# A change to a kernel

A Trainium2 kernel in raw Bass. Each change is traced through the code before it is run; then its result is given, and at the end why.

## The inputs

The reference program's inputs, by name, type and shape:

~~~text
x: float32 [8, 128, 256]
ctx_512: float32 [8, 128, 64]
L0_attn_Wq: float32 [256, 256]
L0_attn_bq: float32 [256]
L0_attn_Wk: float32 [256, 256]
L0_attn_bk: float32 [256]
L0_attn_Wv: float32 [256, 256]
L0_attn_bv: float32 [256]
L0_attn_Wo: float32 [256, 256]
L0_attn_bo: float32 [256]
L0_ffn_gate_w: float32 [8, 256]
L0_ffn_W: float32 [256, 256]
L0_ffn_atoms: float32 [64, 2048]
L0_ffn_expert_atom_weights: float32 [8, 64]
L0_ffn_importance: float32 [8, 2048]
L0_ffn_mask_idx: int32 [2048]
L1_attn_Wq: float32 [256, 256]
L1_attn_Wk: float32 [64, 256]
L1_attn_Wv: float32 [64, 256]
L1_attn_Wo: float32 [256, 256]
L1_xattn_Wq: float32 [256, 256]
L1_xattn_Wkv_expand: float32 [512, 64]
L1_xattn_Wout: float32 [256, 256]
L1_ffn_gate_w: float32 [256, 32]
L1_ffn_w_gate: float32 [32, 256, 176]
L1_ffn_w_up: float32 [32, 256, 176]
L1_ffn_w_down: float32 [32, 176, 256]
L1_ffn_sw_gate: float32 [256, 352]
L1_ffn_sw_up: float32 [256, 352]
L1_ffn_sw_down: float32 [352, 256]
~~~

## The kernel

This version passes the check below. Parts that the changes do not touch are left out, as marked.

~~~python
from contextlib import ExitStack
import numpy as np
import concourse.bass as bass
from concourse import mybir
F32 = mybir.dt.float32
F32R = mybir.dt.float32r
BF16 = mybir.dt.bfloat16
I32 = mybir.dt.int32
U32 = mybir.dt.uint32
ALU = mybir.AluOpType
ACT = mybir.ActivationFunctionType
AX = mybir.AxisListType
B, S, D = 8, 128, 256
KT = D // 128
CTX = 64
EPS = 1e-5
MASKED = -1e30
E0, ATOMS, NS = 8, 64, 2048
# ... lines 19 to 23 left out
LOW = 18
# ... lines 25 to 34 left out
        self.name, self.causal, self.scale = name, causal, scale
        self.wide = wide
        self.own_kv, self.project, self.rope, self.bias, self.out = own_kv, project, rope, bias, out
# ... lines 38 to 57 left out
def wait_apart(T, eng, sem, value):
    eng.wait_ge(sem, value)
    eng.sem_inc(T.passed, 1)
# ... lines 61 to 63 left out
    def sem(self, name):
        self.sems.append(self.nc.alloc_semaphore(f"{self.prefix}_{name}"))
        return self.sems[-1]
# ... lines 67 to 72 left out
def attention(nc, cfgs, T, F):
    V = B * len(cfgs)
    FFN_AT, FFN_HOSTS = 2 * B, B // 2
    STEPS = 11
    own = [cfgs[v // B] for v in range(V)]
    n = [cfg.pairs for cfg in own]
    before = [sum(n[:v]) for v in range(V + 1)]
    place = [v if v < FFN_AT else v + FFN_HOSTS for v in range(V)]
    at_place = {p: v for v, p in enumerate(place)}
    def unit(w):
        return at_place.get(w, -1)
    def has(v):
# ... lines 85 to 90 stand in the diff
        return sum(kind(own[u]) for u in range(v + 1))
    projected = lambda cfg: cfg.project
# ... lines 93 to 97 left out
    with Stage(nc, "at") as stage, ExitStack() as ctx:
        sem = stage.sem
# ... lines 100 to 123 left out
        att_ready = sem("att_ready")
# ... lines 125 to 128 left out
        res_done = sem("res_done")
        stat_done = sem("stat_done")
        aggr_done = sem("aggr_done")
# ... lines 132 to 142 stand in the diff
        v = sem("v")
        eaw_done = sem("eaw_done")
        eaw_on_pe = sem("eaw_on_pe")
# ... lines 146 to 149 left out
        m_ready = sem("m_ready")
# ... lines 151 to 153 left out
        base_used = sem("base_used")
        pair_done = sem("pair_done")
        added = sem("added")
        f_step = sem("f_step")
        f_stat = sem("f_stat")
        f_normed = sem("f_normed")
        weight_exp = sem("weight_exp")
        f_var_done = sem("f_var_done")
        f_rstd_done = sem("f_rstd_done")
# ... lines 163 to 172 stand in the diff
            if c == hosted(w) - 1 and has(soon):
                return soon, 0
# ... lines 175 to 185 left out
            return (T.vaug_wide if own[v].wide else T.vaug)[v % 3]
        @block.sync
# ... lines 188 to 193 stand in the diff
            for j in range(KT):
                sp.dma_start(F.table[j * 128 * 256:(j + 1) * 128 * 256, :].rearrange("(p r) e -> p (r e)", p=128),
                             F.m_re[:, j, :]).then_inc(zeroed, 16)
            later = later_loads(T.arrays, T)
            for dst, src in later:
# ... lines 199 to 210 stand in the diff
                if not (has(m) and own[m].project):
                    return
                if m > 0:
                    pe.wait_ge(q_ready, m)
# ... lines 215 to 220 stand in the diff
                    pe.wait_ge(ln_done, m - B + 1)
                pe.sem_inc(T.passed, 1)
                for j in range(KT):
                    last = pe.transpose(PA[:, j * 128:(j + 1) * 128], T.x_all[:, m % B, j * 128:(j + 1) * 128], T.ident[:])
# ... lines 225 to 254 left out
            def project_v(m):
# ... lines 256 to 258 left out
                if m == 0:
                    pe.wait_ge(second_loaded, 16 * len(second))
# ... lines 261 to 282 left out
            def scores(v, c, u, r):
                j = 2 * (c % 2) + u
                rows = slice(32 * j, 32 * j + 32)
                first = r == 0 and not own[v].causal
# ... lines 287 to 351 left out
            def transpose_maxima(m):
# ... lines 353 to 356 left out
                pe.transpose(PB[:, 0:128], T.nm[:, :].bitcast(F32), T.ident[:]).then_inc(nmt_done, 1)
            def values(pair):
# ... lines 359 to 363 left out
                if c == 0:
                    pe.wait_ge(v_ready, v + 1)
                    if v > 0:
                        pe.wait_ge(att_ready, v)
                for r in range(2):
                    for x in range(4):
                        if cfg.wide:
                            u, kv, slot, first = x // 2, 8 * r + 4 * c + x, 2 * r + x % 2, c == 0 and r == 0
                            quarter, at = kv % 4, kv // 4
                        else:
                            u, kv, slot, first = r, 4 * (c % 2) + 2 * r + c // 2, x, c == 0 and r == 0
# ... lines 375 to 385 left out
            def transpose_att(m):
                if not (has(m) and own[m].out):
                    return
# ... lines 389 to 396 stand in the diff
            def project_out(m):
                if not (has(m) and own[m].out):
                    return
                pe.wait_ge(at_copied, nth(m, with_out))
                for j in range(KT):
# ... lines 402 to 413 stand in the diff
                if t == 0:
                    pe.wait_ge(v, 12)
                pe.wait_ge(eq_ready, t + 1)
                for u in range(ST):
                    last = pe.matmul(M[:, u * 24:(u + 1) * 24], F.eq[t % EQ][:, u * 128:(u + 1) * 128],
                                     F.w3[:, t, :], start=(t == 0 and u == 0), stop=(t == ST - 1), skip_group_check=True)
                last.then_inc(eq_used, 1)
            def ffn_transpose(t):
# ... lines 422 to 424 left out
                if t > 0:
                    pe.wait_ge(base_used, t)
# ... lines 427 to 439 left out
            def ffn_pair(t, q):
                p = 4 * t + q
# ... lines 442 to 451 stand in the diff
                t = tile_of(w, c)
                if w == FFN_AT - 1 and c == 2:
                    ffn_transpose(0)
                elif w == FFN_AT - 1 and c == 3:
# ... lines 456 to 464 left out
            for w, c, count in hosts:
# ... lines 466 to 490 left out
                else:
                    values(previous(w, c))
# ... lines 493 to 502 stand in the diff
                if not (has(m) and own[m].project):
                    return
                act.wait_ge(xt_done, nth(m, projected))
                last = act.activation(T.xT[:, 0:256], PA[:, 0:256], ACT.Copy)
# ... lines 507 to 534 left out
            def exponentials(pair):
# ... lines 536 to 541 left out
                for u in range(2):
                    act.wait_ge(st_done, 2 * t + u + 1)
                    act.activation(T.pt[2 * (t % 2) + u][:, :], STB[u][:, :], ACT.Exp, scale=own[v].scale).then_inc(exp_done, 1)
            def copy_pv(m):
# ... lines 546 to 548 left out
                act.activation(T.pvs[:, :], PV[:, :], ACT.Copy).then_inc(pvs_copied, 1)
# ... lines 550 to 554 left out
            def copy_att(m):
# ... lines 556 to 558 left out
                act.activation(T.atT[:], M[:, 0:256], ACT.Copy).then_inc(at_copied, 1)
            def ffn_xt(t):
# ... lines 561 to 563 left out
                if t == 0:
                    act.wait_ge(m_ready, 2)
# ... lines 566 to 589 stand in the diff
                    copy_pv(unit(w - 1))
                    copy_v(unit(w + 2), (ATTN1, CROSS0, CROSS1))
                elif count == 2:
# ... lines 593 to 602 left out
                elif c == 2:
                    copy_att(unit(w - 1))
# ... lines 605 to 610 stand in the diff
                if not has(m) or own[m] is not ATTN1:
# ... lines 612 to 614 left out
                src = PA[:, 0:320].rearrange("p (h e) -> p h e", e=d)
# ... lines 616 to 619 left out
                dve.tensor_tensor(a, src, cos, ALU.mult).then_inc(rope_a, 1)
                for lo in (0, half):
                    sin = T.rope[:, 8 + lo:8 + lo + half].unsqueeze(1).broadcast_to([128, 40, half])
                    dve.tensor_tensor(r[:, :, lo:lo + half], src[:, :, half - lo:d - lo], sin, ALU.mult).then_inc(rope_a, 1)
                dve.wait_ge(rope_a, (m - FFN_AT + 1) * 3)
# ... lines 625 to 627 left out
                dve.tensor_tensor(out, T.rope_a[:, :].rearrange("p (g j z) -> p g j z", g=5, j=4),
                                  T.rope_b[:, :].rearrange("p (g j z) -> p g j z", g=5, j=4), ALU.add).then_inc(staged, 1)
            def queries(m):
# ... lines 631 to 633 left out
                dve.tensor_tensor(T.qT[m % 3][:, 0:256].rearrange("p (a q) -> p a q", a=2), PA[:, 0:256].rearrange("p (a q) -> p a q", a=2),
                                  T.b_q[:].unsqueeze(2).broadcast_to([128, 2, 128]), ALU.add).then_inc(q_ready, 1)
            def keys(m, wide):
                if not has(m) or own[m].wide != wide:
                    return
                if not wide:
                    dve.wait_ge(t2_done, nth(m, narrow))
                    dve.tensor_tensor(T.kk[m % 3][:, 0:256].rearrange("p (e k) -> p e k", e=2), PB[:, 0:128].unsqueeze(1).broadcast_to([128, 2, 128]),
                                      T.kinds[:, 2:4].unsqueeze(2).broadcast_to([128, 2, 128]), ALU.mult).then_inc(k_ready, 1)
# ... lines 643 to 651 left out
                else:
                    shape = [128, 2, 2, 128]
                    dve.tensor_tensor(out, k.unsqueeze(2).broadcast_to(shape), T.kinds[:, 0:2].unsqueeze(1).unsqueeze(3).broadcast_to(shape),
                                      ALU.mult).then_inc(k_ready, 1)
            def value_rows(m):
                if not has(m) or own[m] is not ATTN0:
# ... lines 658 to 663 stand in the diff
                if not pair:
# ... lines 665 to 671 left out
            def split_maxima(m):
# ... lines 673 to 681 left out
                dve.tensor_tensor(nm[:, :, heads:2 * heads], T.nmf[m % 2][:, :, 0:heads], nm[:, :, 0:heads].bitcast(F32), ALU.subtract).then_inc(nm_split, 1)
            def normalise(m):
# ... lines 684 to 699 left out
                if m > 0:
                    if own[m - 1].out:
                        dve.wait_ge(at_done, nth(m - 1, with_out))
                    else:
                        dve.wait_ge(res_done, m)
                dve.tensor_tensor(att, pv[..., 0:d], rec.unsqueeze(len(shape) - 1).broadcast_to(shape), ALU.mult).then_inc(att_ready, 1)
            def residual(m):
                if not has(m):
                    return
                x = T.x_all[:, m % B, :]
                if m > 0:
# ... lines 711 to 716 stand in the diff
                    dve.wait_ge(out_done, nth(m, with_out))
                    dve.tensor_tensor(T.res[:], M[:, 0:256], x, ALU.add).then_inc(res_done, 1)
                else:
                    dve.wait_ge(att_ready, m + 1)
                    dve.tensor_tensor(T.res[:], T.att[:], x, ALU.add).then_inc(res_done, 1)
                dve.wait_ge(res_done, m + 1)
                dve.bn_stats(T.stats[:], T.res[:]).then_inc(stat_done, 1)
                wait_apart(T, dve, stat_done, m + 1)
                dve.bn_aggr(T.mv[:], T.stats[:]).then_inc(aggr_done, 1)
                dve.wait_ge(aggr_done, m + 1)
                dve.tensor_scalar(T.vare[:], T.mv[:, 1:2], EPS, None, ALU.add).then_inc(var_done, 1)
            def norm(m):
# ... lines 729 to 731 left out
                dve.tensor_scalar(T.x_all[:, m % B, :], T.res[:], T.mv[:, 0:1], T.rstd[:], ALU.subtract, ALU.mult).then_inc(ln_done, 1)
            def choose(t):
                def after(k):
                    dve.wait_ge(f_step, t * STEPS + k)
                dve.wait_ge(base_done, t + 1)
                dve.tensor_scalar(F.logit[:], M[:, 256:264], -50.0, 50.0, ALU.max, ALU.min).then_inc(f_step, 1)
                wait_apart(T, dve, f_step, t * STEPS + 1)
                dve.max(F.top[:], F.logit[:]).then_inc(f_step, 1)
                after(2)
                dve.tensor_tensor(F.wdiff[:], F.top[:, 1:2], F.top[:, 0:1], ALU.subtract).then_inc(f_step, 1)
                dve.max_index(F.topi[:], F.top[:], F.logit[:]).then_inc(f_step, 1)
                after(4)
                dve.tensor_copy(F.topf[:], F.topi[:]).then_inc(f_step, 1)
                dve.wait_ge(weight_exp, t + 1)
                dve.tensor_scalar(F.p1[:], F.wexp[:], 1.0, None, ALU.add).then_inc(f_step, 1)
                after(6)
# ... lines 748 to 779 stand in the diff
                if w == FFN_AT - 1 and c in (1, 2):
                    dve.wait_ge(table_back, 16 * KT)
                    j = c - 1
                    dve.tensor_copy(F.m[:, j, :, :], F.m_re[:, j, :].rearrange("p (r e) -> p e r", e=E0)).then_inc(m_ready, 1)
                elif t is not None and c % 2 == 0:
# ... lines 785 to 798 stand in the diff
                    ffn_norm(B - 1)
            def equal_places(t):
                if t == 0:
                    dve.wait_ge(columns_ready, 2)
                if t >= EQ:
                    dve.wait_ge(eq_used, t - EQ + 1)
                dve.tensor_scalar(F.eq[t % EQ][:], F.idx16, F.col_f[:, t:t + 1], None, ALU.is_equal).then_inc(eq_ready, 1)
            def atom_weights():
                dve.wait_ge(sparse_loaded, 16 * len(sparse))
# ... lines 808 to 819 stand in the diff
                dve.reciprocal(F.imp[:], F.imp[:]).then_inc(v, 1)
# ... lines 821 to 827 stand in the diff
                    dve.wait_ge(v, steps)
                    dve.tensor_copy(F.w3[:, :, part * 8:(part + 1) * 8], imp).then_inc(v, 1)
                    steps += 1
                    if part < 2:
                        dve.wait_ge(v, steps)
                        dve.tensor_tensor(imp, imp, F.w3[:, :, part * 8:(part + 1) * 8], ALU.subtract).then_inc(v, 1)
                        steps += 1
            def entry_sums():
                dve.tensor_scalar(F.pos_hi[:], F.idx_col[:], D - 1, 8, ALU.bitwise_and, ALU.logical_shift_left).then_inc(v, 1)
# ... lines 837 to 839 left out
                dve.wait_ge(eq_used, ST)
                c = M[:, 0:ST * 24].rearrange("p (t s e) -> p t s e", s=3, e=E0)
                dve.tensor_copy(F.sum8[:], c[:, :, 2, :]).then_inc(v, 1)
                for part, n in ((1, 16), (0, 17)):
                    dve.wait_ge(v, n)
                    dve.tensor_tensor(F.sum8[:], c[:, :, part, :], F.sum8[:], ALU.add).then_inc(v, 1)
# ... lines 846 to 848 left out
            dve.wait_ge(first_loaded, 16 * len(first))
            dve.tensor_copy(T.ident_bf[:], T.ident[:])
            dve.tensor_tensor(T.b_k[:], T.b_kk[:].unsqueeze(1).broadcast_to([128, 2, 2]), T.kinds[:, 0:2].unsqueeze(2).broadcast_to([128, 2, 2]), ALU.mult).then_inc(b_k_ready, 1)
            dve.tensor_copy(T.sel[:], T.rounds[:].unsqueeze(2).broadcast_to([128, 12, 128]))
            for i, m in enumerate((T.mask_qk, T.mask_kq)):
# ... lines 854 to 860 stand in the diff
                    split_maxima(unit(w + 1))
                if c == 0:
                    norm(unit(w - 2))
                    rope(unit(w + 2))
# ... lines 865 to 873 left out
                    value_rows(unit(w + 2))
# ... lines 875 to 887 stand in the diff
        @block.gpsimd
        def _(pool):
            def stage_qk(m):
                if not has(m) or own[m] is not CROSS0:
# ... lines 892 to 901 left out
            def rstd(m):
# ... lines 903 to 905 left out
                if m > 0:
# ... lines 907 to 921 stand in the diff
                pool.memset(T.vaug[i][:], 0.0).then_inc(v_cleared, 1)
# ... lines 923 to 930 left out
            pool.memset(T.wd[64:128, UNITS - LOW:, :, :].rearrange("p u j n -> p (u j n)"), 0.0).then_inc(T.low_cleared, 1)
            pool.wait_ge(T.low_cleared, 1)
# ... lines 933 to 941 stand in the diff
                if t is not None and c % 2 == 1:
                    pool.wait_ge(f_var_done, t + 1)
                    pool.tensor_tensor(F.rstd[:], F.vare[:], T.half[:], ALU.pow).then_inc(f_rstd_done, 1)
# ... lines 945 to 956 left out
def flat(x_all, t):
    return x_all[:, bass.ds(t, 1), :].rearrange("p a c -> p (a c)")
def ktiles(w):
    return w.rearrange("(k p) n -> p k n", p=128)
# ... lines 961 to 972 stand in the diff
            (F.atoms[:], a["L0_ffn_atoms"]), (F.idx_row[:], broadcast(a["L0_ffn_mask_idx"]))]
def later_loads(a, T):
    return [(T.rope[:], a["rope"]), (T.a1_wqkv[:, :, 0:256], ktiles(a["L1_attn_Wq"])), (T.a1_wqkv[:, :, 256:320], ktiles(a["L1_attn_Wk"])),
            (T.a1_wqkv[:, :, 320:384], ktiles(a["L1_attn_Wv"])), (T.a1_wo[:], ktiles(a["L1_attn_Wo"])),
# ... lines 977 to 981 left out
def route(nc, a, T, G, banks):
    with Stage(nc, "r") as stage, ExitStack() as ctx:
        sem = stage.sem
# ... lines 985 to 994 left out
        placed = sem("placed")
# ... lines 996 to 1009 left out
        def _(pool):
            def add_share(t):
# ... lines 1012 to 1014 left out
                pool.tensor_tensor(T.x_all[:, t, :], T.x_all[:, t, :], G.share[t % 2][:], ALU.add).then_inc(shared, 1)
            pool.memset(T.wd[64:128, 0:UNITS - LOW, :, :].rearrange("p u j n -> p (u j n)"), 0.0).then_inc(T.high_cleared, 1)
# ... lines 1017 to 1128 left out
        def _(dve):
# ... lines 1130 to 1174 left out
            src = 0
            for shift in (1, 2, 4, 8, 16):
                then(dve.tensor_tensor(G.upto[1 - src][:, 16:48], G.upto[src][:, 16:48], G.upto[src][:, 16 - shift:48 - shift], ALU.add))
                src = 1 - src
# ... lines 1179 to 1220 left out
def load_units(a, T, units, eng, sem):
    lo, hi = max(units.start - 2, 0), units.stop - 2
    at, end = lo + 2, hi + 2
    count = 2 * KT + hi - lo
    for u in range(units.start, 2):
        m = slice(u * MI, (u + 1) * MI)
        eng.dma_start(T.wgu[:, u, :, 0:MI], ktiles(a["L1_ffn_sw_gate"][:, m])).then_inc(sem, 16)
        eng.dma_start(T.wgu[:, u, :, MI:2 * MI], ktiles(a["L1_ffn_sw_up"][:, m])).then_inc(sem, 16)
        eng.dma_start(T.wd[0:MH, UNITS - 1 - u, :, :], a["L1_ffn_sw_down"][m, :].rearrange("(j p) n -> p j n", p=MH)).then_inc(sem, 16)
        count += 3
    for j in range(KT):
        rows = slice(j * 128, (j + 1) * 128)
        eng.dma_start(T.wgu[:, at:end, j, 0:MI], a["L1_ffn_w_gate"][lo:hi, rows, :].rearrange("e p m -> p e m")).then_inc(sem, 16)
        eng.dma_start(T.wgu[:, at:end, j, MI:2 * MI], a["L1_ffn_w_up"][lo:hi, rows, :].rearrange("e p m -> p e m")).then_inc(sem, 16)
    for e in range(lo, hi):
        eng.dma_start(T.wd[0:MH, UNITS - 3 - e, :, :], a["L1_ffn_w_down"][e].rearrange("(j p) n -> p j n", p=MH)).then_inc(sem, 16)
    return 16 * count
def experts(nc, a, T, G, banks):
    with Stage(nc, "e") as stage, ExitStack() as ctx:
        sem = stage.sem
# ... lines 1241 to 1379 left out
def combine(nc, T, G, out):
    with Stage(nc, "c") as stage, ExitStack() as ctx:
        sem = stage.sem
# ... lines 1383 to 1399 left out
        def _(sp):
            for t in range(0, B, 2):
                sp.dma_start(G.y[:, t, :, :], entries[t]).then_inc(loaded[t], 16)
            for t in range(B):
                sp.wait_ge(res, sums + B + 1 + t + 1)
                sp.dma_start(out[t, :, :], T.x_all[:, t, :]).then_inc(stored, 16)
            sp.wait_ge(stored, 16 * B)
        @block.vector
        def _(dve):
            done = 0
            for pair in range(B // 2):
                for k in range(TOP):
                    for t in (2 * pair, 2 * pair + 1):
# ... lines 1413 to 1416 left out
                        dve.scalar_tensor_tensor(T.x_all[:, t, :], G.y[:, t, k, :], G.w[:, t, k:k + 1], T.x_all[:, t, :],
                                                 ALU.mult, ALU.add).then_inc(res, 1)
                        done += 1
            for t in range(B):
                dve.wait_ge(res, sums)
                dve.bn_stats(G.stats[:, t, :], T.x_all[:, t, :]).then_inc(stat, 1)
            for t in range(B):
                dve.wait_ge(stat, t + 1)
                dve.bn_aggr(G.mv[:, t, :], G.stats[:, t, :]).then_inc(res, 1)
            dve.wait_ge(res, sums + B)
            dve.tensor_scalar(G.vare[:], G.mv[:, :, 1], EPS, None, ALU.add).then_inc(res, 1)
            dve.wait_ge(rstd_done, 1)
            for t in range(B):
                dve.tensor_scalar(T.x_all[:, t, :], T.x_all[:, t, :], G.mv[:, t, 0:1], G.rstd[:, t:t + 1],
                                  ALU.subtract, ALU.mult).then_inc(res, 1)
def decoder(nc, a, out):
    with ExitStack() as ctx:
        T, F, G = Tensors(), Tensors(), Tensors()
        banks = [ctx.enter_context(nc.psum_tensor(f"bank{i}", [128, 512], F32)) for i in range(8)]
        T.SB, T.STB, T.PV, T.PA, T.PB, T.M = banks[0:2], banks[2:4], banks[4], banks[5], banks[6], banks[7]
# ... lines 1437 to 1439 left out
        keep = Memory(nc, start, end - weights)
        units = Memory(nc, end - weights, end)
        T.wgu = units("wgu", [128, UNITS, KT, 2 * MI])
# ... lines 1443 to 1449 stand in the diff
        T.row, T.columns_bf = keep("row", [128, 2]), keep("columns_bf", [128, 128], BF16)
        T.spare = keep("spare", [128, SLOTS])
        T.before_bf, T.ones_bf = keep("before_bf", [128, 128], BF16), keep("ones_bf", [128, 128], BF16)
        T.f1_gate = keep("f1_gate", [128, KT, E1])
        T.rstd, T.vare = keep("rstd", [128, 1]), keep("vare", [128, 1])
        T.stats, T.mv = keep("stats", [128, 6]), keep("mv", [128, 2])
        kept = keep.at
        BF, first = BF16, keep.at
        G.xT = keep("g_xT", [128, B, D])
# ... lines 1459 to 1464 left out
        keep.at = onehots_end = max(keep.at, onehots.at)
# ... lines 1466 to 1469 left out
        G.before, G.tied = keep("g_before", [128, B, GROUPS, GROUPS]), keep("g_tied", [128, B, GROUPS, GROUPS])
        G.top, G.topi, G.topf = keep("g_top", [128, B, 8]), keep("g_topi", [128, B, 8], U32), keep("g_topf", [128, B, 8])
# ... lines 1472 to 1482 left out
        G.stats, G.mv = keep("g_stats", [128, B, 6]), keep("g_mv", [128, B, 2])
        G.vare, G.rstd = keep("g_vare", [128, B]), keep("g_rstd", [128, B])
# ... lines 1485 to 1492 left out
        G.out_rows = nc.dram_tensor("out_rows", [(ENTRIES + SLOTS) * 128, D], F32).ap()
        shared_start = middle - (UNITS - LOW) * KT * 2 * MI * 4
        shared_end = middle + (UNITS - LOW) * 2 * D * 4
# ... lines 1496 to 1507 stand in the diff
        T.wo = {"a0": T.a0_wo, "a1": T.a1_wo, "x1": T.x1_wo}
        T.f0_wg = early("f0_wg", [128, KT, 264])
        T.nm, T.nmf = at("nm", [128, 128], F32R), [at(f"nmf{i}", [128, 4, 8]) for i in range(2)]
        T.qT, T.kk = ([at(f"{n}{i}", [128, 512]) for i in range(3)] for n in ("qT", "kk"))
        T.nm1 = at("nm1", [128, 128], F32R)
        T.qs = [at(f"qs{i}", [128, 5, 128]) for i in range(2)]
        T.pt = [at(f"pt{i}", [128, 512]) for i in range(4)]
        T.vaug_wide = [at(f"vaug_wide{i}", [128, 16 * COL]) for i in range(3)]
        T.vaug = [at(f"vaug{i}", [128, 2 * (4 * COL + COL // 2)]) for i in range(3)]
        T.pvs = at("pvs", [128, 512])
        T.xT = at("xT", [128, 384])
        T.att, T.atT, T.rec, T.res, T.xb = at("att", [128, D]), at("atT", [128, D]), at("rec", [128, 32]), at("res", [128, D]), at("xb", [128, D])
        ST = NS // 128
        F.table = nc.dram_tensor("sparse_table", [D * D, E0], F32).ap()
        F.m = at("f_m", [128, KT, E0, D])
        own = Memory(nc, at.at, shared_end)
# ... lines 1524 to 1533 stand in the diff
        F.eaw, F.eawmax, F.eawsum = ff("f_eaw", [E0, ATOMS]), ff("f_eawmax", [E0, 1]), ff("f_eawsum", [E0, 1])
        F.atoms, F.eawT, F.imp = ff("f_atoms", [ATOMS, NS]), ff("f_eawT", [ATOMS, E0]), ff("f_imp", [128, ST * E0])
        F.idx_row, F.idx_col = ff("f_idx_row", [128, NS], I32), ff("f_idx_col", [128, ST], I32)
        F.col_f, F.pos_hi, F.w3 = ff("f_col_f", [128, ST]), ff("f_pos_hi", [128, ST], I32), ff("f_w3", [128, ST, 3 * E0], BF16)
        F.idx16 = ff("f_idx16", [128, NS // 2], U32)[:].bitcast(mybir.dt.uint16)
        F.eq = [ff(f"f_eq{i}", [128, NS], BF16) for i in range(EQ)]
        F.pos, F.sum8 = early("f_pos", [128, ST], I32), early("f_sum8", [128, ST, E0])
        T.arrays = a
        T.passed, T.later_loaded, T.low_loaded, T.low_cleared, T.high_loaded, T.high_cleared = (
            ctx.enter_context(nc.semaphore(n)) for n in ("passed", "later_loaded", "low_loaded", "low_cleared", "high_loaded", "high_cleared"))
# ... lines 1544 to 1547 left out
def constants():
    q, k = np.arange(128)[:, None], np.arange(128)[None, :]
    masks = np.concatenate([np.where(k > q, MASKED, 0.0), np.where(q > k, MASKED, 0.0)], 1).astype(np.float32)
    row = np.arange(128)[:, None] % 32
    kinds = np.concatenate([row // 16 == np.arange(2), row // 8 == np.arange(2)], 1).astype(np.float32)
    wide, narrow = np.arange(4), np.arange(8)
    rounds = np.concatenate([(row < 8) & (row % 4 == wide), (row < 16) & (row % 8 == narrow)], 1).astype(np.float32)
# ... lines 1555 to 1557 left out
    rope = np.concatenate([cos, cos, -sin, sin], 1).astype(np.float32)
# ... lines 1559 to 1568 left out
def layout(inputs):
# ... lines 1570 to 1573 left out
    for name in ("L0_attn_bq", "L0_attn_bk"):
        a[name] = a[name].reshape(2, 128).T
    a["importance"] = a.pop("L0_ffn_importance").reshape(E0, NS // 128, 128).transpose(2, 1, 0).reshape(128, -1)
# ... lines 1577 to 1582 stand in the diff
    from concourse.bass_utils import run_bass_kernel_spmd
    nc = bacc.Bacc("TRN2", target_bir_lowering=False, num_devices=1)
    arrays = {f"in_{k}": v for k, v in layout(inputs).items()}
# ... lines 1586 to 1589 left out
~~~

## The check

Each version is built for the chip and then run in the instruction-level simulator with its race detector on. The run must end, and the outputs must be finite and agree with the reference within bounds. A version can fail by a data race, a semaphore race, a deadlock, NaN or inf, wrong values, a read of memory that it has not written, or a refusal by the build. The simulator fills memory that was never written with NaN and refuses most reads of bytes that still belong to an earlier tile.

## Change 1, to the kernel above

~~~diff
--- before.py
+++ after.py
@@ -85,6 +85,12 @@
         return 0 <= v < V
     def hosted(w):
         return max([n[unit(p)] for p in (w, w + 1) if p in at_place] or [n[0] if w < 0 else 4])
+    def expert_bank(t, q):
+        return T.STB[q % 2] if t == 0 else (T.PV, T.STB[0], T.STB[1])[(4 * (t - 1) + q) % 3]
+    def emptied(t, q):
+        if t == 0:
+            return 2 * (q - 1)
+        return 2 * (4 * t + q - 2)
     def tile_of(w, c):
         return 2 * (w - FFN_AT) + c // 2 if FFN_AT <= w < FFN_AT + FFN_HOSTS else None
     def nth(v, kind):
@@ -132,11 +138,12 @@
         var_done = sem("var_done")
         rstd_done = sem("rstd_done")
         ln_done = sem("ln_done")
-        placed = sem("placed")
+        placed = [sem(f"placed{i}") for i in range(4)]
         rope_a = sem("rope_a")
         table_back = sem("table_back")
         first_loaded = sem("first_loaded")
         second_loaded = sem("second_loaded")
+        third_loaded = sem("third_loaded")
         sparse_loaded = sem("sparse_loaded")
         cleared = sem("cleared")
         zeroed = sem("zeroed")
@@ -163,10 +170,12 @@
         block = ctx.enter_context(nc.Block())
         PA, PB, M, PV = T.PA, T.PB, T.M, T.PV
         ST = NS // 128
-        EARLY = {(-2, 1): range(0, 5), (-1, 0): range(5, 10), (-1, 1): range(10, 16)}
-        EARLY_PE = {(-1, 0): range(0, 5), (-1, 1): range(5, 10), (0, 0): range(10, 16)}
-        first, second, sparse = first_loads(T.arrays, T), second_loads(T.arrays, T), sparse_loads(T.arrays, F)
+        VALUES_AT, EQUAL_AT = B + 1, B + 2
+        first, second, third = first_loads(T.arrays, T), second_loads(T.arrays, T), third_loads(T.arrays, T)
+        sparse = sparse_loads(T.arrays, F)
         sparse_done = 18
+        def cycle(w, c):
+            return 4 * (w - EQUAL_AT) + c
         SB, STB = T.SB, T.STB
         def s_pair(w, c):
             nxt, soon = unit(w + 1), unit(w + 2)
@@ -188,6 +197,8 @@
         def _(sp):
             for dst, src in first:
                 sp.dma_start(dst, src).then_inc(first_loaded, 16)
+            for dst, src in third:
+                sp.dma_start(dst, src).then_inc(third_loaded, 16)
             for dst, src in sparse:
                 sp.dma_start(dst, src).then_inc(sparse_loaded, 16)
             sp.wait_ge(cleared, 1)
@@ -199,12 +210,12 @@
                 sp.dma_start(dst, src).then_inc(T.later_loaded, 16)
             T.later_count = 16 * len(later)
             sp.wait_ge(T.low_cleared, 1)
-            sp.wait_ge(v, sparse_done)
-            T.low_count = load_units(T.arrays, T, range(LOW), sp, T.low_loaded)
-            sp.wait_ge(placed, NS // 128 * 16)
+            for t in range(4):
+                sp.wait_ge(placed[t], ST // 4 * 16)
             for j in range(KT):
                 sp.dma_start(F.m_re[:, j, :], F.table[j * 128 * 256:(j + 1) * 128 * 256, :]
                              .rearrange("(p r) e -> p (r e)", p=128)).then_inc(table_back, 16)
+            T.low_count = load_units(T.arrays, T, range(LOW), sp, T.low_loaded)
         @block.tensor
         def _(pe):
             def transpose_x(m):
@@ -215,6 +226,8 @@
                     pe.wait_ge(v_ready, m)
                 else:
                     pe.wait_ge(first_loaded, 16 * len(first))
+                if m == 1:
+                    pe.wait_ge(third_loaded, 16 * len(third))
                 if own[m] is ATTN1:
                     pe.wait_ge(f_normed, m - FFN_AT + 1)
                 elif m >= B:
@@ -389,8 +402,6 @@
                 pe.wait_ge(att_ready, m + 1)
                 if m > 0:
                     pe.wait_ge(res_done, m)
-                else:
-                    pe.wait_ge(v, sparse_done)
                 for j in range(KT):
                     last = pe.transpose(M[:, j * 128:(j + 1) * 128], T.att[:, j * 128:(j + 1) * 128], T.ident[:])
                 last.then_inc(at_done, 1)
@@ -402,12 +413,14 @@
                     last = pe.matmul(M[:, 0:256], T.atT[:, j * 128:(j + 1) * 128], T.wo[own[m].name][:, j, :],
                                      start=(j == 0), stop=(j == KT - 1))
                 last.then_inc(out_done, 1)
+            def transpose_atoms():
+                pe.wait_ge(res_done, B)
+                pe.wait_ge(v, 3)
+                pe.transpose(M[0:ATOMS, 384:384 + E0], F.eaw[:], T.ident[0:E0, 0:E0]).then_inc(eaw_on_pe, 1)
             def expert_atoms():
-                pe.wait_ge(v, 3)
-                pe.transpose(PV[0:ATOMS, 128:128 + E0], F.eaw[:], T.ident[0:E0, 0:E0]).then_inc(eaw_on_pe, 1)
                 pe.wait_ge(v, 4)
                 for t in range(ST):
-                    last = pe.matmul(PV[:, t * E0:(t + 1) * E0], F.atoms[:, t * 128:(t + 1) * 128], F.eawT[:],
+                    last = pe.matmul(M[:, 384 + t * E0:384 + (t + 1) * E0], F.atoms[:, t * 128:(t + 1) * 128], F.eawT[:],
                                      start=True, stop=True)
                 last.then_inc(eaw_on_pe, 1)
             def add_equal(t):
@@ -442,10 +455,12 @@
                 if p == 0:
                     pe.wait_ge(exp_done, 2 * before[FFN_AT])
                     pe.wait_ge(m_ready, 2)
-                if p >= 2:
-                    pe.wait_ge(added, 2 * (p - 1))
+                if p == 4:
+                    pe.wait_ge(att_ready, FFN_AT)
+                elif p >= 2:
+                    pe.wait_ge(added, emptied(t, q))
                 for j in range(KT):
-                    last = pe.matmul(STB[q % 2][:, :], F.xT[t % 2][:, j * 128:(j + 1) * 128], F.m[:, j, 2 * q:2 * q + 2, :],
+                    last = pe.matmul(expert_bank(t, q)[:, :], F.xT[t % 2][:, j * 128:(j + 1) * 128], F.m[:, j, 2 * q:2 * q + 2, :],
                                      start=(j == 0), stop=(j == KT - 1))
                 last.then_inc(pair_done, 1)
             def ffn(w, c):
@@ -493,10 +508,13 @@
                     transpose_maxima(unit(w + 1))
                     transpose_x(unit(w + 3))
                 ffn(w, c)
-                if (w, c) == (-2, 0):
+                if (w, c) == (VALUES_AT, 0):
+                    transpose_atoms()
+                if (w, c) == (VALUES_AT, 2):
                     expert_atoms()
-                for t in EARLY_PE.get((w, c), ()):
-                    add_equal(t)
+                for t in (2 * cycle(w, c) - 2, 2 * cycle(w, c) - 1):
+                    if 0 <= t < ST:
+                        add_equal(t)
         @block.scalar
         def _(act):
             def copy_xt(m):
@@ -566,24 +584,25 @@
                 if t >= 2:
                     act.wait_ge(pair_done, 4 * t - 4)
                 act.activation(F.xT[t % 2][:], M[:, 0:256], ACT.Copy).then_inc(f_xt_copied, 1)
+            def ffn_weight(t):
+                if t == B:
+                    return
+                act.wait_ge(f_step, t * STEPS + 3)
+                act.activation(F.wexp[:], F.wdiff[:], ACT.Exp).then_inc(weight_exp, 1)
             def ffn(w, c):
                 t = tile_of(w, c)
                 if w == FFN_AT - 1 and c == 3:
                     ffn_xt(0)
-                elif t is not None and c % 2 == 0:
-                    act.wait_ge(f_step, t * STEPS + 3)
-                    act.activation(F.wexp[:], F.wdiff[:], ACT.Exp).then_inc(weight_exp, 1)
-                elif t is not None:
+                elif t == 0 and c == 0:
+                    ffn_weight(0)
+                elif t is not None and c % 2 == 1:
                     ffn_xt(t + 1)
+                    ffn_weight(t + 1)
             for dst, src in second:
                 act.dma_start(dst, src).then_inc(second_loaded, 16)
             for w, c, count in hosts:
                 exponentials(t_pair(w, c))
                 ffn(w, c)
-                if (w, c) == (-2, 0):
-                    act.wait_ge(v, 1)
-                    act.activation(F.eaw[:], F.eaw[:], ACT.Exp, bias=F.eawmax[:], accum_out=F.eawsum[:]).then_inc(eaw_done, 1)
-                    act.activation(F.imp[:], F.imp[:], ACT.Exp, scale=-1.0).then_inc(eaw_done, 1)
                 if count == 2 and c == 0:
                     copy_q(unit(w + 2), True)
                     copy_q(unit(w + 2), False)
@@ -605,6 +624,10 @@
                 else:
                     copy_maxima(unit(w + 1))
                     copy_xt(unit(w + 3))
+                if (w, c) == (4, 1):
+                    act.wait_ge(v, 1)
+                    act.activation(F.eaw[:], F.eaw[:], ACT.Exp, bias=F.eawmax[:], accum_out=F.eawsum[:]).then_inc(eaw_done, 1)
+                    act.activation(F.imp[:], F.imp[:], ACT.Exp, scale=-1.0).then_inc(eaw_done, 1)
         @block.vector
         def _(dve):
             def rope(m):
@@ -658,6 +681,8 @@
                     return
                 if m < 3:
                     dve.wait_ge(v_ones, 6)
+                if m == 0:
+                    dve.wait_ge(second_loaded, 16 * len(second))
                 dve.wait_ge(vproj_done, m + 1)
                 dve.tensor_tensor(own[m].values(vaug(m))[..., 0:own[m].d], own[m].kv_heads(PA[:, 0:256]), own[m].kv_heads(T.b_v[:]), ALU.add).then_inc(v_ready, 1)
             def maxima(pair):
@@ -711,6 +736,8 @@
                     wait_apart(T, dve, ln_done, m)
                 if own[m].out:
                     if own[m].bias:
+                        if m == 0:
+                            dve.wait_ge(third_loaded, 16 * len(third))
                         dve.tensor_tensor(T.xb[:], x, T.b_o[:], ALU.add).then_inc(bias_done, 1)
                         dve.wait_ge(bias_done, nth(m, biased))
                         x = T.xb[:]
@@ -748,32 +775,33 @@
                 dve.reciprocal(F.p0[:], F.p1[:]).then_inc(f_step, 1)
                 after(7)
                 dve.tensor_tensor(F.p1[:], F.p0[:], F.wexp[:], ALU.mult).then_inc(f_step, 1)
-                dve.tensor_scalar(F.rw[:], T.iota[:, 0:E0], F.topf[:, 0:1], F.p0[:], ALU.is_equal, ALU.mult).then_inc(f_step, 1)
+                dve.tensor_scalar(F.rw[t % 2][:], T.iota[:, 0:E0], F.topf[:, 0:1], F.p0[:], ALU.is_equal, ALU.mult).then_inc(f_step, 1)
                 after(9)
                 dve.tensor_scalar(F.rw1[:], T.iota[:, 0:E0], F.topf[:, 1:2], F.p1[:], ALU.is_equal, ALU.mult).then_inc(f_step, 1)
                 after(10)
-                dve.tensor_tensor(F.rw[:], F.rw[:], F.rw1[:], ALU.add).then_inc(f_step, 1)
+                dve.tensor_tensor(F.rw[t % 2][:], F.rw[t % 2][:], F.rw1[:], ALU.add).then_inc(f_step, 1)
             def ffn_start(t):
-                dve.tensor_tensor(F.acc[:, 0, :], M[:, 0:256], T.x_all[:, t, :], ALU.add).then_inc(base_used, 1)
-                dve.wait_ge(base_used, t + 1)
-                dve.wait_ge(f_step, t * STEPS + STEPS)
+                dve.tensor_tensor(F.acc[t % 2][:, 0, :], M[:, 0:256], T.x_all[:, t, :], ALU.add).then_inc(base_used, 1)
             def ffn_add(t, e):
                 if e % 2 == 0:
                     dve.wait_ge(pair_done, t * 4 + (e // 2 + 1))
                 if e:
                     dve.wait_ge(added, t * E0 + e)
-                dve.scalar_tensor_tensor(F.acc[:, (e + 1) % 2, :], STB[e // 2 % 2][:, (e % 2) * 256:(e % 2 + 1) * 256],
-                                         F.rw[:, e:e + 1], F.acc[:, e % 2, :], ALU.mult, ALU.add).then_inc(added, 1)
+                else:
+                    dve.wait_ge(base_used, t + 1)
+                    dve.wait_ge(f_step, t * STEPS + STEPS)
+                dve.scalar_tensor_tensor(F.acc[t % 2][:, (e + 1) % 2, :], expert_bank(t, e // 2)[:, (e % 2) * 256:(e % 2 + 1) * 256],
+                                         F.rw[t % 2][:, e:e + 1], F.acc[t % 2][:, e % 2, :], ALU.mult, ALU.add).then_inc(added, 1)
             def ffn_stats(t):
                 dve.wait_ge(added, t * E0 + E0)
-                dve.bn_stats(F.stats[:], F.acc[:, 0, :]).then_inc(f_stat, 1)
+                dve.bn_stats(F.stats[:], F.acc[t % 2][:, 0, :]).then_inc(f_stat, 1)
                 wait_apart(T, dve, f_stat, t * 2 + 1)
                 dve.bn_aggr(F.mv[:], F.stats[:]).then_inc(f_stat, 1)
                 dve.wait_ge(f_stat, t * 2 + 2)
                 dve.tensor_scalar(F.vare[:], F.mv[:, 1:2], EPS, None, ALU.add).then_inc(f_var_done, 1)
             def ffn_norm(t):
                 dve.wait_ge(f_rstd_done, t + 1)
-                dve.tensor_scalar(T.x_all[:, t, :], F.acc[:, 0, :], F.mv[:, 0:1], F.rstd[:], ALU.subtract, ALU.mult).then_inc(f_normed, 1)
+                dve.tensor_scalar(T.x_all[:, t, :], F.acc[t % 2][:, 0, :], F.mv[:, 0:1], F.rstd[:], ALU.subtract, ALU.mult).then_inc(f_normed, 1)
                 dve.wait_ge(f_normed, t + 1)
             def ffn(w, c):
                 t = tile_of(w, c)
@@ -785,14 +813,19 @@
                     if t == 0:
                         dve.wait_ge(m_ready, 2)
                         dve.wait_ge(T.later_loaded, T.later_count)
-                    choose(t)
-                    if t > 0:
+                        choose(0)
+                        ffn_start(0)
+                    else:
                         ffn_norm(t - 1)
-                    ffn_start(t)
                     for e in range(E0 // 2):
                         ffn_add(t, e)
                 elif t is not None:
-                    for e in range(E0 // 2, E0):
+                    for e in range(E0 // 2, E0 - 2):
+                        ffn_add(t, e)
+                    if t + 1 < B:
+                        choose(t + 1)
+                        ffn_start(t + 1)
+                    for e in range(E0 - 2, E0):
                         ffn_add(t, e)
                     ffn_stats(t)
                 elif w == FFN_AT + FFN_HOSTS and c == 0:
@@ -808,12 +841,14 @@
                 dve.tensor_reduce(F.eawmax[:], F.eaw[:], AX.X, ALU.max, negate=True).then_inc(v, 1)
                 dve.tensor_copy(F.col_f[:], F.idx_col[:]).then_inc(columns_ready, 1)
                 dve.tensor_copy(F.idx16, F.idx_row[:]).then_inc(columns_ready, 1)
+            def normal_weights():
                 dve.wait_ge(eaw_done, 1)
                 dve.reciprocal(F.eawsum[:], F.eawsum[:]).then_inc(v, 1)
                 dve.wait_ge(v, 2)
                 dve.tensor_scalar(F.eaw[:], F.eaw[:], F.eawsum[:], None, ALU.mult).then_inc(v, 1)
+            def atom_columns():
                 dve.wait_ge(eaw_on_pe, 1)
-                dve.tensor_copy(F.eawT[:], PV[0:ATOMS, 128:128 + E0]).then_inc(v, 1)
+                dve.tensor_copy(F.eawT[:], M[0:ATOMS, 384:384 + E0]).then_inc(v, 1)
                 dve.wait_ge(eaw_done, 2)
                 dve.tensor_scalar(F.imp[:], F.imp[:], 1.0, None, ALU.add).then_inc(v, 1)
                 dve.wait_ge(v, 5)
@@ -821,7 +856,7 @@
             def entry_values():
                 dve.wait_ge(v, 6)
                 dve.wait_ge(eaw_on_pe, 2)
-                dve.tensor_tensor(F.imp[:], PV[:, 0:ST * E0], F.imp[:], ALU.mult).then_inc(v, 1)
+                dve.tensor_tensor(F.imp[:], M[:, 384:384 + ST * E0], F.imp[:], ALU.mult).then_inc(v, 1)
                 imp = F.imp[:].rearrange("p (t e) -> p t e", e=E0)
                 steps = 7
                 for part in range(3):
@@ -854,7 +889,6 @@
                 dve.tensor_copy(m[:].rearrange("p (h k) -> p h k", h=4),
                                 T.masks[:, i * 128:(i + 1) * 128].unsqueeze(1).broadcast_to([128, 4, 128]))
             dve.wait_ge(b_k_ready, 1)
-            dve.wait_ge(second_loaded, 16 * len(second))
             for w, c, count in hosts:
                 maxima(s_pair(w, c))
                 if c == count - 2:
@@ -875,13 +909,18 @@
                 if c == count - 1:
                     residual(unit(w - 1))
                 ffn(w, c)
-                if (w, c) == (-2, 0):
+                if (w, c) == (4, 1):
                     atom_weights()
-                if (w, c) == (-2, 1):
+                if (w, c) == (5, 1):
+                    normal_weights()
+                if (w, c) == (VALUES_AT, 1):
+                    atom_columns()
+                if (w, c) == (VALUES_AT, 3):
                     entry_values()
-                for t in EARLY.get((w, c), ()):
-                    equal_places(t)
-                if (w, c) == (0, 1):
+                for t in (2 * cycle(w, c), 2 * cycle(w, c) + 1):
+                    if 0 <= t < ST:
+                        equal_places(t)
+                if cycle(w, c) == ST // 2 + 1:
                     entry_sums()
             dve.tensor_copy(T.before_bf[:], T.before[:])
             dve.tensor_copy(T.columns_bf[:], T.columns[:])
@@ -907,15 +946,15 @@
                     pool.wait_ge(ln_done, m)
                 pool.tensor_tensor(T.rstd[:], T.vare[:], T.half[:], ALU.pow).then_inc(rstd_done, 1)
             def place_entries(t):
-                if not 0 <= t < NS // 128:
-                    return
-                if t > 0:
-                    wait_apart(T, pool, placed, t * 16)
-                else:
+                if not 0 <= t < ST:
+                    return
+                if t == 0:
                     pool.wait_ge(v, sparse_done)
                     pool.wait_ge(zeroed, 16 * KT)
+                if t >= 4:
+                    wait_apart(T, pool, placed[t % 4], t // 4 * 16)
                 pool.indirect_dma_start(F.table[:, :], bass.IndirectOffsetOnAxis(ap=F.pos[:, t:t + 1], axis=0),
-                                        F.sum8[:, t, :], None).then_inc(placed, 16)
+                                        F.sum8[:, t, :], None).then_inc(placed[t % 4], 16)
             pool.memset(F.m_re[:], 0.0).then_inc(cleared, 1)
             for i in range(3):
                 pool.memset(T.vaug_wide[i][:], 0.0).then_inc(v_cleared, 1)
@@ -933,9 +972,8 @@
             for w, c, count in hosts:
                 if c == 0:
                     stage_qk(unit(w + 3))
-                    place_entries(2 * w - 2)
-                if c == 1:
-                    place_entries(2 * w - 1)
+                for t in range(3 * (cycle(w, c) - ST // 2 - 2), 3 * (cycle(w, c) - ST // 2 - 1)):
+                    place_entries(t)
                 if c == count - 1:
                     rstd(unit(w - 1))
                 t = tile_of(w, c)
@@ -961,12 +999,12 @@
 def broadcast(v):
     return v.rearrange("(a n) -> a n", a=1).broadcast_to([128, v.shape[0]])
 def first_loads(a, T):
-    return [(T.ident[:], a["ident"]), (T.x_all[:], a["x"].rearrange("b p c -> p b c")),
-            (T.a0_wqk[:, :, 0:256], ktiles(a["L0_attn_Wq"])), (T.a0_wqk[:, :, 256:512], ktiles(a["L0_attn_Wk"])),
-            (T.b_q[:], a["L0_attn_bq"]), (T.b_kk[:], a["L0_attn_bk"]), (T.kinds[:], a["kinds"]), (T.masks[:], a["masks"]),
-            (T.rounds[:], a["rounds"])]
+    return [(T.packed[:], a["packed"]), (T.x_all[:, 0, :], a["x"][0]),
+            (T.a0_wqk[:, :, 0:256], ktiles(a["L0_attn_Wq"])), (T.a0_wqk[:, :, 256:512], ktiles(a["L0_attn_Wk"]))]
 def second_loads(a, T):
-    return [(T.a0_wv[:], ktiles(a["L0_attn_Wv"])), (T.b_v[:], broadcast(a["L0_attn_bv"])), (T.a0_wo[:], ktiles(a["L0_attn_Wo"])),
+    return [(T.a0_wv[:], ktiles(a["L0_attn_Wv"])), (T.b_v[:], broadcast(a["L0_attn_bv"]))]
+def third_loads(a, T):
+    return [(T.x_all[:, 1:B, :], a["x"][1:B].rearrange("b p c -> p b c")), (T.a0_wo[:], ktiles(a["L0_attn_Wo"])),
             (T.b_o[:], broadcast(a["L0_attn_bo"])), (T.c_all[:], a["ctx_512"].rearrange("b p c -> p b c"))]
 def sparse_loads(a, F):
     return [(F.idx_col[:], a["mask_idx_columns"]), (F.eaw[:], a["L0_ffn_expert_atom_weights"]), (F.imp[:], a["importance"]),
@@ -1443,7 +1481,8 @@
         middle = units.at
         T.wd = units("wd", [128, UNITS, 2, D])
         T.x_all = keep("x_all", [128, B, D])
-        T.ident = keep("ident", [128, 128])
+        T.packed = keep("packed", [128, 404])
+        T.ident = T.packed[:, 0:128]
         T.half = keep("half", [128, 1])
         T.iota = keep("iota", [128, E1])
         T.lower = keep("lower", [128, GROUPS * GROUPS])
@@ -1496,12 +1535,13 @@
         early = Memory(nc, kept, end - weights)
         at = Memory(nc, shared_start, shared_end)
         T.before, T.columns = early("before", [128, 128]), early("columns", [128, 128])
-        T.masks, T.kinds, T.rope = early("masks", [128, 256]), early("kinds", [128, 4]), early("rope", [128, 16])
-        T.rounds, T.sel = early("rounds", [128, 12]), early("sel", [128, 12, 128], F32R)
+        T.masks, T.kinds, T.rope = T.packed[:, 128:384], T.packed[:, 384:388], early("rope", [128, 16])
+        T.rounds, T.sel = T.packed[:, 388:400], early("sel", [128, 12, 128], F32R)
         T.c_all = early("c_all", [128, B, CTX])
         T.ident_bf = early("ident_bf", [128, 128], BF16)
         T.mask_qk, T.mask_kq = early("mask_qk", [128, 512], BF16), early("mask_kq", [128, 512], BF16)
-        T.b_q, T.b_kk, T.b_k, T.b_v, T.b_o = early("b_q", [128, 2]), early("b_kk", [128, 2]), early("b_k", [128, 2, 2]), early("b_v", [128, 256]), early("b_o", [128, 256])
+        T.b_q, T.b_kk = T.packed[:, 400:402], T.packed[:, 402:404]
+        T.b_k, T.b_v, T.b_o = early("b_k", [128, 2, 2]), early("b_v", [128, 256]), early("b_o", [128, 256])
         T.a0_wqk, T.a0_wv, T.a0_wo = early("a0_wqk", [128, KT, 512]), early("a0_wv", [128, KT, 256]), early("a0_wo", [128, KT, 256])
         T.a1_wqkv, T.a1_wo = early("a1_wqkv", [128, KT, 384]), early("a1_wo", [128, KT, 256])
         T.x1_wq, T.x1_wkv, T.x1_wo = early("x1_wq", [128, KT, 256]), early("x1_wkv", [CTX, 512]), early("x1_wo", [128, KT, 256])
@@ -1524,10 +1564,10 @@
         F.m_re = at("f_m_re", [128, KT, D * E0])
         T.rope_a, T.rope_b = own("rope_a", [128, 320]), own("rope_b", [128, 320])
         F.xT = [own(f"f_xT{i}", [128, D]) for i in range(2)]
-        F.acc = own("f_acc", [128, 2, D])
+        F.acc = [own(f"f_acc{i}", [128, 2, D]) for i in range(2)]
         F.logit, F.top, F.topi, F.topf = own("f_logit", [128, 8]), own("f_top", [128, 8]), own("f_topi", [128, 8], U32), own("f_topf", [128, 8])
         F.wdiff, F.wexp, F.p0, F.p1 = (own(n, [128, 1]) for n in ("f_wdiff", "f_wexp", "f_p0", "f_p1"))
-        F.rw, F.rw1 = own("f_rw", [128, 8]), own("f_rw1", [128, 8])
+        F.rw, F.rw1 = [own(f"f_rw{i}", [128, 8]) for i in range(2)], own("f_rw1", [128, 8])
         F.rstd, F.vare = own("f_rstd", [128, 1]), own("f_vare", [128, 1])
         F.stats, F.mv = own("f_stats", [128, 6]), own("f_mv", [128, 2])
         ff = Memory(nc, end - weights, shared_start)
@@ -1577,6 +1617,7 @@
     a["mask_idx_columns"] = a["L0_ffn_mask_idx"].reshape(NS // 128, 128).T
     a = {k: np.ascontiguousarray(v) for k, v in a.items()}
     a.update(constants())
+    a["packed"] = np.concatenate([a.pop("ident"), a.pop("masks"), a.pop("kinds"), a.pop("rounds"), a.pop("L0_attn_bq"), a.pop("L0_attn_bk")], 1)
     return a
 def kernel(**inputs):
     import concourse.bacc as bacc
~~~

### Trace

1. Hunks in order.
 - `expert_bank`, `emptied`: FFN pairs rotate over PV, STB0, STB1 for t ≥ 1.
 - `placed` becomes four semaphores; `third_loaded` is new.
 - The EARLY tables become `VALUES_AT` = 9, `EQUAL_AT` = 10, `cycle`.
 - SP: third loads added, four `placed` waits, `load_units` moved behind the `F.m_re` loads.
 - PE: `third_loaded` wait at m == 1; the wait on `v` in `transpose_att` removed; atom products moved from PV to M[:, 384:512]; bank waits of `ffn_pair`; `add_equal` schedule.
 - ACT: `ffn_weight` split off; the atom Exp moved to (4, 1).
 - DVE: second/third waits moved; `F.rw` and `F.acc` doubled; `choose(t+1)` and `ffn_start(t+1)` put before the last two adds of t; sparse work rescheduled.
 - Pool: `place_entries` three per cycle, four semaphores.
 - Loads and layout: `packed` [128, 404], its slices, and the host concatenation.

2. Packed. Widths are 128 + 256 + 4 + 12 + 2 + 2 = 404. Host order ident, masks, kinds, rounds, bq, bk matches slices 0:128, 128:384, 384:388, 388:400, 400:402, 402:404. The biases are already `reshape(2, 128).T`. Names agree; the first four DMAs raise `first_loaded` to 64, and PE and DVE wait for `16 * len(first)`.

3. Do the moved loads reach every reader? x_all 1..7: PE waits `third_loaded` before `transpose_x(1)`. a0_wo is read by PE in `project_out(0)`, later in the same queue than that wait. b_o: DVE waits at m == 0 in `residual`, and x_all rows 1.. are read there only afterwards. b_v: the wait on `second_loaded` now stands in `value_rows` at m == 0. c_all's Pool reader is left out (`stage_qk`); it belongs to units 8..15, whose inputs come after `ln_done`, hence after DVE's third wait. No gap shows.

4. Cycle counts. `w == FFN_AT - 1 and c == 3` means CROSS0 units have four cycles, so w = 9..15 have c 0..3. The old table used only c 0 and 1 at negative w, so ATTN0 has two; (4, 1) and (5, 1) exist.

5. Atom chain on M. DVE (4,1) makes v = 1; ACT (4,1) waits v ≥ 1; DVE (5,1) makes v = 3. PE (9,0) waits `res_done` ≥ 8 and v ≥ 3, and transposes into M columns 384:392. DVE (9,1) copies, v = 4. PE (9,2) waits 4 and fills 384 + 16·8 = 512, exactly the bank's end. DVE (9,3) reads after `eaw_on_pe` 2; parts take v from 7 to 12. PE's first `add_equal` waits 12. Every handover is closed.

6. Does another group disturb the running sums in M[:, 0:384]? `start` at t == 0, u == 0 clears the bank's bits; the rest overwrite, then add, as the Trainium skill states for `first_mm`. Between (10,1) and (12,0) `transpose_att` and `project_out` return unless `own[m].out`; `T.wo` has only a0, a1, x1, so CROSS0 has none. `res_done` ≥ 8 shows unit 7's M was read. `ffn_transpose(0)` comes at (15,2), long after `entry_sums` at (12,1). The removed wait in `transpose_att` protected early uses of M that no longer exist.

7. Equal places. DVE at cycle k writes t = 2k, 2k+1; PE at k+1 uses them; cycle 8 brings `eq_used` to 16, and `entry_sums` at cycle 9 waits 16. The wait `eq_used >= t - EQ + 1` asks, for t = 2k+1, only tiles up to 2k+1−EQ; EQ's value is left out, but any EQ ≥ 2 is served by PE by cycle k. No circular wait.

8. Placement. Cycle 10, (12,2), places 0..2; cycle 15, (13,3), places 15. t = 4 waits placed[0] ≥ 16, t = 15 waits placed[3] ≥ 48; SP waits 64 each. One DMA per semaphore is in flight, so no count can be met by another's increments.

9. Are concurrent placements safe in DRAM? t = 0..3 scatter into `F.table` with nothing between them, where formerly `wait_apart` serialised all. If two entries of `mask_idx` in neighbouring tiles are equal, two unordered DMAs write one row. The values agree: `add_equal` sums over all equal indices, so both rows hold the same numbers and the final table is the same whichever lands last. One old scatter already could hold duplicates across its 128 rows. Whether the detector compares indirect destinations, and whether indices repeat, is not printed. This stays open as a possible B.

10. `load_units` overwrites `ff` buffers. It follows all four `placed` waits, which follow v ≥ 18, which follows `eq_used` 16; eq, idx16, imp, atoms and w3 are dead by then. sum8 and pos live in `early`. Closed.

11. Expert banks. p = 2, 3 wait 2, 4 (pairs 0, 1 added). p = 4 uses PV after `att_ready` 16. p = 5 uses STB0, last held by pair 2: needs 6, gets 2·(4+1−2) = 6. p = 6: STB1, pair 3, 8. p = 7: PV, pair 4, 10. p = 31 is (24+3)%3 = 0, PV, waiting 58 for pair 28. DVE picks the same function.

12. Does `values` of unit 16 overwrite PV while adds 63, 64 read it? The printed waits, `v_ready` and `att_ready` 16, do not say. It needs the exponentials of unit 16, whose STB scores must follow pairs 29 and 30; their wait is left out. A wait for all 64 adds would cover PV. By cycle order, DVE finishes t = 7 at (19,3), before PE works at w = 20. Not settled, but no failure can be shown.

13. Early `choose(t+1)`. DVE has done 8t+6 adds. PE's pair q = 3 of t needs 8t+2 (4 at t = 0), so PE is not held by DVE and can reach the next base. ACT at odd c does `ffn_xt(t+1)`, then waits f_step 11(t+1)+3, which `choose(t+1)` supplies at wdiff; `ffn_weight(0)` serves (16,0); t + 1 == B returns. PE's base position is left out; nothing printed closes a cycle.

14. Reuse. acc[(t+1)%2] was last read by `ffn_norm(t-1)`, with `f_normed` waited. rw[(t+1)%2] was last read by the adds of t−1, waited through `added`. wexp is rewritten only after eleven steps of the previous tile. mv is rewritten by `ffn_stats(t)` after `ffn_norm(t-1)`. Growth is about 2 KiB in `own`; its total cannot be formed.

15. Weighing. No certain fault was found. Open risks are the overlapping scatters (B, if indirect destinations are compared) and PV at the end of the FFN (B). The riskiest new access, the PV write of p = 4, is closed by `pe.wait_ge(att_ready, FFN_AT)`. The forecast is a pass, with a data race as the main alternative.

Verdict before the run: it passes the check (chance of passing: 62 in 100).

### Result

The version failed with a data race.

~~~text
RaceCondition: Single-core race (core 0)
WRITE(sparse_table) without proper synchronization with prior op WRITE(sparse_table) that updates at_placed2 to 16, but this WRITE only waited on at_placed2 >= 0. Both are SDMA packets (numbered per (queue, engine) ring, over the whole run, in the order their producers registered them): prior is packet #2 on SWDGE queue 0 (qPoolDynamic) engine 15; current is packet #4 on SWDGE queue 0 (qPoolDynamic) engine 0: different SDMA engines of one queue, and nothing but a waited semaphore orders packets across engines. Remedy: wait the earlier DMA's semaphore before issuing the later one, or keep every [cut]
Prior Instruction I-7677 :  PL DMACopy out=[dt.float32@sparse_table_set:[[8, 65536], [1, 8]]] in=[dt.float32@f_sum8_218_set+16:[[128, 128], [1, 8]], dt.int32@f_pos_217_set+2:[[16, 128], [1, 1]], R[Pool_last_index_7675]] queue=qPoolDynamic mode=Copy oob_is_err=True cce_op=AluOpType.bypass single_packet=False ant_dge_precooked=False  update:S[at_placed2]+=16
Current Instruction I-7685 :  PL DMACopy out=[dt.float32@sparse_table_set:[[8, 65536], [1, 8]]] in=[dt.float32@f_sum8_218_set+32:[[128, 128], [1, 8]], dt.int32@f_pos_217_set+4:[[16, 128], [1, 1]], R[Pool_last_index_7683]] queue=qPoolDynamic mode=Copy oob_is_err=True cce_op=AluOpType.bypass single_packet=False ant_dge_precooked=False  update:S[at_placed0]+=16
~~~

## Trying a fix

Step 9 found this. By `F.sum8` offsets 16 and 32, the prior write is t = 2 (`at_placed2`, engine 15) and the current one t = 4 (`at_placed0`, engine 0). `if t >= 4:` waits only for t = 0. Each scatter must wait for its predecessor's full count.

~~~diff
--- before.py
+++ after.py
@@ -952,6 +952,6 @@
                     pool.wait_ge(v, sparse_done)
                     pool.wait_ge(zeroed, 16 * KT)
-                if t >= 4:
-                    wait_apart(T, pool, placed[t % 4], t // 4 * 16)
+                if t > 0:
+                    wait_apart(T, pool, placed[(t - 1) % 4], ((t - 1) // 4 + 1) * 16)
                 pool.indirect_dma_start(F.table[:, :], bass.IndirectOffsetOnAxis(ap=F.pos[:, t:t + 1], axis=0),
                                         F.sum8[:, t, :], None).then_inc(placed[t % 4], 16)
~~~

Tile 4 now waits `placed[3]` at 16, tile 5 `placed[0]` at 32; each wait follows the earlier ones in Pool's program order, so every scatter comes after all before it. Each semaphore still ends at 64 for SP, with fifteen calls of `wait_apart`, as before the change. No new cycle appears, since each wait needs only a scatter already issued. The FFN's bank rotation and early `choose` run later and may hide another fault; that is the main risk. Chance of passing: 80 in 100.

The patched version passed the check.

The pass confirms that ordering the scatters removes the race, and no other fault showed; the patched version was not run on a chip. The patch cures it: each tile waits for its predecessor, and earlier waits carry over in Pool's program order. It gives up the overlap of scatters, so the four semaphores now count one serial chain. Three placements per cycle stay. No run tested the FFN hunks alone.

## Why change 1 failed

The deciding rule, in the message and in the Trainium skill's page "DMA: Bandwidth & Descriptors", is that only a waited completion semaphore orders packets on different engines. Before the change `wait_apart(T, pool, placed, t * 16)` gave that order for every tile after 0. That the two tiles share a table row is likely; the rows are not printed.

On a chip the reported pair is likely harmless (not run): `add_equal` sums every equal index, so repeated entries should carry the same bytes. The checker objects to the order alone.

The trace in hindsight. Step 9 reached the place but left it open, leaning on equal values: "The values agree ... the final table is the same whichever lands last." That likely holds, but equal bytes do not answer a check for ordering. The equality compare in `equal_places` suggests that repeated indices are expected, so unordered writes to one row had to be weighed as a fault.

Step 9 also drew the window too small. It spoke of "t = 0..3", but waiting for tile t−4 alone leaves t−3 to t−1 free at every later t; the reported pair lies partly outside that window.

Step 8's "One DMA per semaphore is in flight" is right, yet it answers only whether a count can be met by another's increment. Step 15 then ranked the true fault as an open risk under a pass, and wrongly called the PV write of p = 4 the riskiest new access.

On step 12, the patched version passes with `expert_bank` and the waits on PV untouched, so the check found no fault there. The wait that protects PV at unit 16 likely stands in left-out lines.

To carry over. When a chain of scatters into one DRAM tensor is split over several semaphores, list for each scatter which earlier ones are covered by its own wait or by a wait before it in the same queue. Treat any uncovered pair that may share a row as a race for this checker, even if the bytes written are equal.
